# A change to a kernel

A Trainium2 kernel in raw Bass. Each change is traced through the code before it is run; then its result is given, and at the end why.

## The inputs

From the reference program:

~~~python
kernel_name = 'mk_adj_resnorm_d1_adj_r2_b901a1'
_drawn_inputs = setup_inputs
def setup_inputs(seed: int=0):
    np.random.seed(seed)
    _w = jnp.asarray
    def _rec_inputs():
        import jax
        import jax.numpy as jnp
        _gk = jax.random.key(seed)
        x = -1.394e-06 + 0.9999 * jax.random.normal(jax.random.fold_in(_gk, 1), (4096, 256), jnp.float32)
        _a = jax.random.bernoulli(jax.random.fold_in(_gk, 2), 0.000488281, (4096, 4096))
        _a = jnp.logical_or(_a, jnp.eye(4096, dtype=bool))
        adj = _a
        return (x, adj)
    x, adj = _rec_inputs()
    def _L0_gnn_setup():
        import jax, jax.numpy as jnp
        import numpy as np
        import math
        N = 4096
        D_IN = 256
        LOCAL_D = 256
        GLOBAL_D = 256
        key = jax.random.key(seed)
        ks = jax.random.split(key, 16)
        s = 1.0 / math.sqrt(D_IN)
        adj = jax.random.bernoulli(ks[0], 0.01, (N, N))
        adj = adj | jnp.eye(N, dtype=bool)
        return {'adj_matrix': adj, 'x': jax.random.normal(ks[1], (N, D_IN), jnp.float32), 'masked_x': jax.random.normal(ks[2], (N, D_IN), jnp.float32), 'Wlq': jax.random.normal(ks[3], (D_IN, LOCAL_D), jnp.float32) * s, 'Wlk': jax.random.normal(ks[4], (D_IN, LOCAL_D), jnp.float32) * s, 'Wlv': jax.random.normal(ks[5], (D_IN, D_IN), jnp.float32) * s, 'blv': jax.random.normal(ks[6], (D_IN,), jnp.float32) * 0.01, 'Wgq': jax.random.normal(ks[7], (D_IN, GLOBAL_D), jnp.float32) * s, 'Wgk': jax.random.normal(ks[8], (D_IN, GLOBAL_D), jnp.float32) * s, 'Wgv': jax.random.normal(ks[9], (D_IN, D_IN), jnp.float32) * s, 'bgv': jax.random.normal(ks[10], (D_IN,), jnp.float32) * 0.01, 'Wes': jax.random.normal(ks[11], (D_IN, 1), jnp.float32) * s, 'Wev': jax.random.normal(ks[12], (D_IN, D_IN), jnp.float32) * s, 'bev': jax.random.normal(ks[13], (D_IN,), jnp.float32) * 0.01}
    _L0_gnn_all = _L0_gnn_setup()
    _L0_gnn_in = {k: v for k, v in _L0_gnn_all.items() if k in ('masked_x', 'Wlq', 'Wlk', 'Wlv', 'blv', 'Wgq', 'Wgk', 'Wgv', 'bgv', 'Wes', 'Wev', 'bev')}
    del _L0_gnn_all
    return {'x': x, 'adj': adj, 'L0_gnn_masked_x': _L0_gnn_in['masked_x'], 'L0_gnn_Wlq': _L0_gnn_in['Wlq'], 'L0_gnn_Wlk': _L0_gnn_in['Wlk'], 'L0_gnn_Wlv': _L0_gnn_in['Wlv'], 'L0_gnn_blv': _L0_gnn_in['blv'], 'L0_gnn_Wgq': _L0_gnn_in['Wgq'], 'L0_gnn_Wgk': _L0_gnn_in['Wgk'], 'L0_gnn_Wgv': _L0_gnn_in['Wgv'], 'L0_gnn_bgv': _L0_gnn_in['bgv'], 'L0_gnn_Wes': _L0_gnn_in['Wes'], 'L0_gnn_Wev': _L0_gnn_in['Wev'], 'L0_gnn_bev': _L0_gnn_in['bev']}
def setup_inputs(seed=0):
    import zlib
    import numpy as np
    out = dict(_drawn_inputs(seed))
    spreads = {}
    factors = {'L0_gnn_blv': 8.0,
     'L0_gnn_Wgq': 8.0,
     'L0_gnn_Wgk': 8.0,
     'L0_gnn_Wgv': 24.336,
     'L0_gnn_bgv': 33.996,
     'L0_gnn_bev': 33.413}
    for name, (base, spread) in spreads.items():
        noise = np.random.default_rng([zlib.crc32(name.encode()), seed]).standard_normal(out[name].shape)
        drawn = base * np.exp(spread * noise) if base else spread * noise
        out[name] = jnp.asarray(drawn.astype(out[name].dtype))
    for name, factor in factors.items():
        out[name] = (out[name] * factor).astype(out[name].dtype)
    return out
~~~

## The kernel

This version passes the check below. Parts that the changes do not touch are left out, as marked.

~~~python
import numpy as np
import concourse.bass as bass
from concourse import mybir
from contextlib import ExitStack
F32 = mybir.dt.float32
F16 = mybir.dt.float16
I32 = mybir.dt.int32
U32 = mybir.dt.uint32
U16 = mybir.dt.uint16
U8 = mybir.dt.uint8
ALU = mybir.AluOpType
ACT = mybir.ActivationFunctionType
AX = mybir.AxisListType
N = 4096
D = 256
P = 128
H = D // P
TILES = N // P
GROUP = 512
GROUPS = N // GROUP
CHUNKS = GROUP // P
MASKED = -1000000000.0
UNLISTED = -1.0e30
SURE = 9.0e8
SCALE = 1.0 / 16.0
EPS = 1e-05
G = 8
NG = TILES // G
PAIRS = TILES // 2
WORDS = 256
SLOTS = 16
LEVELS = 2
LISTED = GROUP - P
LC = LISTED // P
CENTRE = 2048.0
EXPONENT = 0x7F800000
STEPS_OF_GROUP = 53
AHEAD = 4
EARLY = 6
ROWS = 8
def build(nc, x, adj, masked_x, Wlq, Wlk, Wlv, blv, Wgq, Wgk, Wgv, bgv, Wes, Wev, bev, out):
    ctx = ExitStack()
    with ctx:
        def sb(name, shape, dt=F32):
            return ctx.enter_context(nc.sbuf_tensor(name, shape, dt))
        def sem(name):
            return ctx.enter_context(nc.semaphore(name))
# ... lines 48 to 61 left out
        A = sb("A", [P, H, D])
# ... lines 63 to 71 left out
        before = sb("before", [P, P])
# ... lines 73 to 105 left out
        R = sb("R", [P, G, SLOTS + 2], F16)
# ... lines 107 to 114 left out
        x_own = [carve[:, (ROWS + i) * D:(ROWS + i + 1) * D] for i in range(ROWS)]
        x_list = [carve[:, (2 * ROWS + LC * i) * D:(2 * ROWS + LC * (i + 1)) * D].rearrange("p (c d) -> p c d", c=LC)
                  for i in range(AHEAD)]
        adj_first = [carve[:, (2 * ROWS + 8 * i) * D:(2 * ROWS + 8 * (i + 1)) * D].bitcast(U8).rearrange("p (j n) -> p j n", j=2)
                     for i in range(2)]
        TT_early = [sb(f"TT_early{i}", [P, D]) for i in range(EARLY - 1)]
        E_early = [x_all[:, 2 * i:2 * i + 2, :].rearrange("p t d -> p (t d)")[:, 0:D + 2] for i in range(EARLY - 3)]
        mT = sb("mT", [P, H, P])
        TT = [sb(f"TT{i}", [P, H * P]) for i in range(2)]
        idx_t = [sb(f"idx_t{i}", [P, LC], U32) for i in range(AHEAD)]
        E = [sb(f"E{i}", [P, D + 2]) for i in range(AHEAD)]
        em = [sb(f"em{i}", [P, 1]) for i in range(2)]
        bias = [sb(f"bias{i}", [P, GROUP]) for i in range(2)]
        S = [sb(f"S{i}", [P, GROUP]) for i in range(2)]
        PT = [sb(f"PT{i}", [P, CHUNKS, P]) for i in range(2)]
        stT = [sb(f"stT{i}", [3, P]) for i in range(2)]
        OT = [sb(f"OT{i}", [P, H, P]) for i in range(2)]
        mT_early = [halves(S[i // 2][:, i % 2 * D:(i % 2 + 1) * D]) if i < 4 else PT[0][:, (i - 4) * H:(i - 3) * H, :] for i in range(EARLY)]
        mx = [sb(f"mx{i}", [P, 1]) for i in range(2)]
        negm = [sb(f"negm{i}", [P, 1]) for i in range(AHEAD)]
        st = [sb(f"st{i}", [P, 8]) for i in range(AHEAD)]
        acc = [sb(f"acc{i}", [P, D]) for i in range(2)]
        acc2 = [sb(f"acc2{i}", [P, D]) for i in range(2)]
        y = [sb(f"y{i}", [P, D]) for i in range(2)]
        o_t = [sb(f"o_t{i}", [P, D]) for i in range(2)]
        stats = [sb(f"stats{i}", [P, 6]) for i in range(2)]
        mv = [sb(f"mv{i}", [P, 2]) for i in range(2)]
        ve = [sb(f"ve{i}", [P, 1]) for i in range(2)]
        rstd = [sb(f"rstd{i}", [P, 1]) for i in range(2)]
        bank = [ctx.enter_context(nc.psum_tensor(f"bank{i}", [P, 512], F32)) for i in range(8)]
        S_ = {}
        def s(name):
            if name not in S_:
                S_[name] = sem("s_" + name)
            return S_[name]
        for n in ("w w1 x const gconst own zeroed or1 or2 or3 code top decode counts offs R masks G idx "
                  "wT wTc prod prodc xsum passed_v passed_p mTp mT TTp TT Ep E em stp stT "
                  "idxc bias xTp xT Sp Sm negm exp PTp PT OTp OT Wp ep acc y st pw norm verdict verdictp").split():
            s(n)
        nW = 10 * 16
        def loaded(name, t, buf, of, dmas=1):
            return 16 * dmas // of * (t - buf) + 16 * dmas
        for i in range(2):
            s(f"out{i}")
        for i in range(4):
            s(f"adj{i}")
            s(f"x{i}")
        for i in range(AHEAD):
            s(f"gath{i}")
        for i in range(ROWS):
            s(f"rows{i}")
        LEAD = 4
        LAG = 2
        def TT_of(t, k):
            return TT_early[t] if isinstance(t, int) and t < EARLY - 1 else TT[k % 2]
        def E_of(t, k):
            return E_early[t] if isinstance(t, int) and t < EARLY - 3 else E[k % AHEAD]
        def early(t):
            return isinstance(t, int) and t < EARLY
        def tile(t):
            return not isinstance(t, int) or 0 <= t < TILES
        def listed(g):
            return not isinstance(g, int) or g < NG
        def some_wait(n):
            return not isinstance(n, int) or n > 0
        def schedule(eng, step):
            for j in range(G):
                step(0, j - LEAD, j, (j + G - LEAD) % G)
            with eng.Fori(1, NG - 1) as g:
                for j in range(G):
                    step(g, G * g + (j - LEAD), j, (j + G - LEAD) % G)
            for j in range(G + LEAD + LAG):
                step(NG - 1, G * (NG - 1) - LEAD + j, j, (j + G - LEAD) % G)
        block_ctx = nc.Block()
        block = block_ctx.__enter__()
        @block.sync
        def _(sp):
            def load_pair(p, buf):
                sp.dma_start((adj_p + adj_first)[buf][:, :, :], adj[bass.ts(p, 2 * P), :].rearrange("(j p) n -> p j n", p=P)).then_inc(s(f"adj{buf}"), 16)
            def rows_in(t, r):
                sp.dma_start(m_row[r], masked_x[bass.ts(t, P), :]).then_inc(s(f"rows{r}"), 16)
                sp.dma_start(x_own[r], x[bass.ts(t, P), :]).then_inc(s(f"rows{r}"), 16)
            load_pair(0, 0)
            for name, a in (("wlq", Wlq), ("wlk", Wlk), ("wgq", Wgq)):
                sp.dma_start(w[name][:, :, :], half(a)).then_inc(s("w1"), 16)
            load_pair(1, 1)
            for t in range(EARLY):
                rows_in(t, t)
            load_pair(2, 2)
            load_pair(3, 3)
            for q in range(4):
                ts = slice(q * TILES // 4, (q + 1) * TILES // 4)
                sp.dma_start(x_all[:, ts, :], rows(x)[:, ts, :]).then_inc(s(f"x{q}"), 16)
            for name, a in (("wlv", Wlv), ("wgk", Wgk), ("wgv", Wgv)):
                sp.dma_start(w[name][:, :, :], half(a)).then_inc(s("w"), 16)
            sp.dma_start(wevx[:, :, 0:D], half(Wev)).then_inc(s("w"), 16)
            sp.dma_start(wevx[:, :, D + 1:D + 2], half(Wes), allow_slow_non_contiguous=True).then_inc(s("w"), 16)
            for i, a in ((1, bev), (2, blv)):
                sp.dma_start(three[i:i + 1, :], a.rearrange("(a n) -> a n", a=1)).then_inc(s("w"), 16)
            for b, a in ((blv_b, blv), (bev_b, bev), (bgv_b, bgv)):
                sp.dma_start(b[:, 0:D], a.rearrange("(a n) -> a n", a=1).broadcast_to([P, D])).then_inc(s("w"), 16)
            def step(g, t, j, k):
                if tile(t + 5) and not early(t + 5):
                    if some_wait(t - 2):
                        sp.wait_ge(s("norm"), t - 2)
                    rows_in(t + 5, (k + 5) % ROWS)
                first = (g + 1) * (G // 2)
                if listed(g + 1) and j == 0:
                    sp.wait_ge(s("or1"), first)
                    load_pair(first, 0)
                    load_pair(first + 1, 1)
                elif listed(g + 1) and j < G // 2 - 1:
                    sp.wait_ge(s("or1"), first + j)
                    load_pair(first + j + 1, (j + 1) % 2)
                if tile(t - 2):
                    sp.wait_ge(s("norm"), t - 1)
                    sp.dma_start(out[bass.ts(t - 2, P), :], o_t[k % 2][:, :]).then_inc(s(f"out{k % 2}"), 16)
            schedule(sp, step)
            for b in range(2):
                sp.wait_ge(s(f"out{b}"), 8 * TILES)
        @block.gpsimd
        def _(pool):
            g_ = nc.gpsimd
            g_.memset(ident[:, :], 0.0).then_inc(s("gconst"), 1)
            g_.memset(ones[:, :], 1.0).then_inc(s("gconst"), 1)
            g_.memset(zero_blk[:, :], 0).then_inc(s("gconst"), 1)
            g_.iota(word_row[:, :], [[1, WORDS]], base=0, channel_multiplier=0, allow_small_or_imprecise_dtypes=True).then_inc(s("gconst"), 1)
            pool.wait_ge(s("gconst"), 4)
            def own_block(p, j, buf):
                t = 2 * p + j
                a = (adj_p + adj_first)[buf]
                blk = a[:, j, bass.ts(t, P)]
                g_.tensor_copy(one(mask_own[:, bass.ts(t, 1), :]), blk).then_inc(s("own"), 1)
                pool.wait_ge(s("own"), t + 1)
                pool.sem_inc(s("passed_p"), 1)
                g_.tensor_copy(a[:, j, :].bitcast(U32)[:, bass.ts(t, P // 4)], zero_blk[:, :]).then_inc(s("zeroed"), 1)
            def own_blocks(p, buf, first=False):
                pool.wait_ge(s(f"adj{buf}"), 16 if first else loaded("adj", p - 2, buf, 2))
                pool.sem_inc(s("passed_p"), 1)
                for j in range(2):
                    own_block(p, j, buf)
            own_blocks(0, 0, first=True)
            g_.affine_select(out=ident[:, :], in_=ident[:, :], compare_op=ALU.not_equal, fill=1.0,
                             base=0, pattern=[[-1, P]], channel_multiplier=1).then_inc(s("const"), 1)
            g_.affine_select(out=before[:, :], in_=ones[:, :], compare_op=ALU.is_gt, fill=0.0,
                             base=0, pattern=[[1, P]], channel_multiplier=-1).then_inc(s("const"), 1)
# ... lines 261 to 263 left out
            g_.iota(place_row[:, :], [[1, LISTED]], base=0, channel_multiplier=0, allow_small_or_imprecise_dtypes=True).then_inc(s("const"), 1)
            g_.iota(place_col[:, :, :], [[0, G], [P, LC], [0, 2]], base=0, channel_multiplier=1, allow_small_or_imprecise_dtypes=True).then_inc(s("const"), 1)
            g_.iota(slot_row[:, :], [[1, SLOTS // 2]], base=0, channel_multiplier=0, allow_small_or_imprecise_dtypes=True).then_inc(s("const"), 1)
            for p in range(1, G // 2):
                own_blocks(p, p, first=True)
            for i in range(2):
                pool.wait_ge(s(f"x{2 * i}"), 16)
                pool.wait_ge(s(f"x{2 * i + 1}"), 16)
                g_.tensor_tensor(x_all[:, 16 * i:16 * i + 8, :], x_all[:, 16 * i:16 * i + 8, :], x_all[:, 16 * i + 8:16 * i + 16, :], ALU.add).then_inc(s("xsum"), 1)
            def step(g, t, j, k):
                if tile(t + 3):
                    r = (k + 3) % AHEAD
                    if j:
                        pool.wait_ge(s("idx"), g + 1)
                    if some_wait(t):
                        pool.wait_ge(s("OTp"), t)
                    pool.sem_inc(s("passed_p"), 1)
                    g_.tensor_copy(idx_t[r][:, :], one(idx_all[:, bass.ts(t + 3, 1), :])).then_inc(s("idxc"), 1)
                    pool.wait_ge(s("idxc"), t + 4)
                    pool.sem_inc(s("passed_p"), 1)
                    for c in range(LC):
                        g_.indirect_dma_start(out=x_list[r][:, c, :], out_offset=None, in_=x,
                                              in_offset=bass.IndirectOffsetOnAxis(ap=idx_t[r][:, c:c + 1], axis=0),
                                              bounds_check=N - 1).then_inc(s(f"gath{r}"), 16)
                if tile(t - 1):
                    b = (k + 1) % 2
                    pool.wait_ge(s("st"), 2 * t)
                    g_.tensor_tensor(ve[b][:, :], mv[b][:, 1:2], eps_col[:, :], ALU.add).then_inc(s("pw"), 1)
                    pool.wait_ge(s("pw"), 2 * t - 1)
                    g_.tensor_tensor(rstd[b][:, :], ve[b][:, :], power[:, :], ALU.pow).then_inc(s("pw"), 1)
                if listed(g + 1) and j < G // 2:
                    own_blocks((g + 1) * (G // 2) + j, j % 2)
            schedule(pool, step)
        @block.scalar
        def _(act):
            a_ = nc.scalar
            for i, k in enumerate(("wlq", "wlk", "wgq")):
                act.wait_ge(s("wT"), i + 1)
                a_.copy(wT[k][:, :, :], halves(bank[5 + i][:, :])).then_inc(s("wTc"), 1)
            act.wait_ge(s("prod"), 1)
            a_.mul(A[:, :, :], halves(bank[3][:, :]), SCALE).then_inc(s("prodc"), 1)
            for t in range(EARLY):
                act.wait_ge(s("mTp"), t + 1)
                a_.copy(mT_early[t], halves(bank[6][:, 0:H * P])).then_inc(s("mT"), 1)
                act.wait_ge(s("TTp"), t + 1)
                a_.copy(TT_of(t, t)[:, :], bank[6][:, 0:H * P]).then_inc(s("TT"), 1)
            act.wait_ge(s("prod"), 2)
            for h in range(H):
                a_.copy(xbarB[:, h, :], bank[1 + h][:, 0:1].broadcast_to([P, P])).then_inc(s("prodc"), 1)
            act.wait_ge(s("prod"), 3)
            a_.copy(gKT[:, :], bank[3][:, 0:H]).then_inc(s("prodc"), 1)
            act.wait_ge(s("prod"), 4)
            a_.copy(three[0:1, :], bank[0][0:1, 0:D]).then_inc(s("prodc"), 1)
            a_.copy(gV_b[:, :], bank[0][:, 0:D]).then_inc(s("prodc"), 1)
            act.wait_ge(s("prod"), 5)
            act.wait_ge(s("w"), nW)
            a_.mul(wevx[:, :, D], bank[4][:, 0:H], SCALE).then_inc(s("prodc"), 1)
            for t in range(EARLY):
                act.wait_ge(s("Ep"), t + 1)
                a_.copy(E_of(t, t)[:, :], bank[6][:, 0:D + 2]).then_inc(s("E"), 1)
            def step(g, t, j, k):
                if tile(t + 2):
                    b = k % 2
                    if some_wait(t + 1):
                        act.wait_ge(s("Sm"), t + 1)
                    else:
                        act.wait_ge(s("masks"), G)
                    a_.activation(bias[b][:, 0:P], one(mask_own[:, bass.ts(t + 2, 1), :]), ACT.Copy, scale=-UNLISTED, bias=UNLISTED).then_inc(s("bias"), 1)
                    a_.activation(bias[b][:, P:GROUP], one(mask_list[:, bass.ts(t + 2, 1), :]), ACT.Copy, scale=-UNLISTED, bias=UNLISTED).then_inc(s("bias"), 1)
                if tile(t + 2) and not early(t + 2):
                    act.wait_ge(s("mTp"), t + 3)
                    a_.copy(mT[:, :, :], halves(bank[6][:, 0:H * P])).then_inc(s("mT"), 1)
                if tile(t):
                    act.wait_ge(s("stp"), t + 1)
                    a_.copy(stT[k % 2][:, :], bank[4][0:3, 2 * P:3 * P]).then_inc(s("stT"), 1)
                if tile(t + 1):
                    r = (k + 1) % AHEAD
                    b = (k + 1) % 2
                    act.wait_ge(s("negm"), t + 2)
                    a_.activation(S[b][:, :], S[b][:, :], ACT.Exp, bias=negm[r][:, 0:1], accum_out=st[r][:, 2:3]).then_inc(s("exp"), 1)
                    a_.activation(st[r][:, 0:2], E_of(t + 1, k + 1)[:, D:D + 2], ACT.Exp, bias=negm[r][:, 0:1]).then_inc(s("exp"), 1)
                if tile(t + 2):
                    b = k % 2
                    for h in range(H):
                        act.wait_ge(s("xTp"), 2 * (t + 2) + h + 1)
                        a_.copy(xT[b][:, h, :], bank[h][:, :]).then_inc(s("xT"), 1)
                if tile(t + 2) and not early(t + 2):
                    b = k % 2
                    act.wait_ge(s("TTp"), t + 3)
                    a_.copy(TT[b][:, :], bank[6][:, 0:H * P]).then_inc(s("TT"), 1)
                if tile(t):
                    b = k % 2
                    act.wait_ge(s("OTp"), t + 1)
                    a_.copy(OT[b][:, :, :], halves(bank[4][:, 0:H * P])).then_inc(s("OT"), 1)
                if tile(t + 2) and not early(t + 2):
                    act.wait_ge(s("Ep"), t + 3)
                    if some_wait(t - 1):
                        act.wait_ge(s("acc"), t - 1)
                    a_.copy(E[(k + 2) % AHEAD][:, :], bank[6][:, 0:D + 2]).then_inc(s("E"), 1)
            schedule(act, step)
        @block.vector
        def _(dve):
            v_ = nc.vector
            def pack(g, i):
                if True:
                    p = g * (G // 2) + i
                    a = (adj_first[i - 2] if isinstance(g, int) and g == 0 and i >= 2 else adj_p[i % 2])[:, :, :].bitcast(U32)
                    dve.wait_ge(s("zeroed"), 2 * p + 2)
                    v_.scalar_tensor_tensor(or1[:, :, :], a[:, :, 512:1024], 4, a[:, :, 0:512],
                                            ALU.logical_shift_left, ALU.bitwise_or).then_inc(s("or1"), 1)
                    dve.wait_ge(s("or1"), p + 1)
                    v_.scalar_tensor_tensor(or2[:, :, :], or1[:, :, 256:512], 2, or1[:, :, 0:256],
                                            ALU.logical_shift_left, ALU.bitwise_or).then_inc(s("or2"), 1)
                    dve.wait_ge(s("or2"), p + 1)
                    v_.scalar_tensor_tensor(or3[:, :, :], or2[:, :, 128:256], 1, or2[:, :, 0:128],
                                            ALU.logical_shift_left, ALU.bitwise_or).then_inc(s("or3"), 1)
                    dve.wait_ge(s("or3"), p + 1)
                    v_.scalar_tensor_tensor(code[:, :, :], or3[:, :, :].bitcast(U16), 256.0,
                                            word_row[:, :].unsqueeze(1).broadcast_to([P, 2, WORDS]),
                                            ALU.mult, ALU.add).then_inc(s("code"), 1)
                    dve.wait_ge(s("code"), p + 1)
                    dve.sem_inc(s("passed_v"), 1)
                    for j in range(2):
                        for h in range(2):
                            v_.max(top[:, 2 * i + j, h * 8:h * 8 + 8], code[:, j, h * P:(h + 1) * P]).then_inc(s("top"), 1)
            flat = lambda a: a.rearrange("p t s -> p (t s)")
            def decode(g):
                base = g * STEPS_OF_GROUP
                dve.wait_ge(s("top"), (g + 1) * 2 * G)
                v_.tensor_copy(topi[:, :], flat(top[:, :, :])).then_inc(s("decode"), 1)
                dve.wait_ge(s("decode"), base + 1)
                v_.tensor_scalar(word_i[:, :], topi[:, :], 8, None, ALU.logical_shift_right).then_inc(s("decode"), 1)
                v_.tensor_scalar(place2[:, :], topi[:, :], 255, 1, ALU.bitwise_and, ALU.logical_shift_left).then_inc(s("decode"), 1)
                dve.wait_ge(s("decode"), base + 2)
                v_.tensor_scalar(bits[:, 0, :], word_i[:, :], 2.0, None, ALU.mult).then_inc(s("decode"), 1)
                for l in range(LEVELS):
                    dve.wait_ge(s("decode"), base + 4 + 2 * l)
                    v_.tensor_scalar(high[:, l, :], bits[:, l, :].bitcast(I32), EXPONENT, None, ALU.bitwise_and).then_inc(s("decode"), 1)
                    dve.wait_ge(s("decode"), base + 5 + 2 * l)
                    v_.tensor_tensor(bits[:, l + 1, :], bits[:, l, :], high[:, l, :].bitcast(F32), ALU.subtract).then_inc(s("decode"), 1)
                k = 4 + 2 * LEVELS
                dve.wait_ge(s("decode"), base + k)
                raw = bits[:, 0:LEVELS, :].bitcast(I32)
                v_.tensor_scalar(kx[:, :, :], raw, 14, 0xE00, ALU.logical_shift_right, ALU.bitwise_and).then_inc(s("decode"), 1)
                v_.tensor_scalar(ku[:, :, :], raw, 26, 1, ALU.logical_shift_right, ALU.bitwise_and).then_inc(s("decode"), 1)
                v_.tensor_scalar(kv[:, :, :], bits[:, 0:LEVELS, :], 1.0, None, ALU.min).then_inc(s("decode"), 1)
                dve.wait_ge(s("decode"), base + k + 2)
                v_.tensor_tensor(high[:, :, :], kx[:, :, :], ku[:, :, :], ALU.bitwise_or).then_inc(s("decode"), 1)
                dve.wait_ge(s("decode"), base + k + 4)
                v_.tensor_tensor(kx[:, :, :], high[:, :, :], place2[:, :].unsqueeze(1).broadcast_to([P, LEVELS, G * SLOTS]), ALU.bitwise_or).then_inc(s("decode"), 1)
                dve.wait_ge(s("decode"), base + k + 5)
                v_.scalar_tensor_tensor(cand[:, :, :], kx[:, :, :], 1.0, kv[:, :, :], ALU.add, ALU.mult).then_inc(s("decode"), 1)
            def compact(g):
                base, k = g * STEPS_OF_GROUP, 14
                dve.wait_ge(s("decode"), base + k)
                dve.sem_inc(s("passed_v"), 1)
# ... lines 420 to 481 left out
            def scores(t, b, r, Et):
# ... lines 483 to 485 left out
                dve.wait_ge(s("Sp"), t + 1)
                if some_wait(t - 1):
                    dve.wait_ge(s("PTp"), t - 1)
                dve.sem_inc(s("passed_v"), 1)
# ... lines 490 to 494 left out
            def p_transposed(t, b):
                dve.wait_ge(s("PTp"), t + 1)
                v_.tensor_copy(PT[b][:, :, :], bank[3][:, :].rearrange("p (c q) -> p c q", c=CHUNKS)).then_inc(s("PT"), 1)
            def epilogue(t, j, Et):
                b, r, q = j % 2, j % AHEAD, j % ROWS
                dve.wait_ge(s("exp"), 2 * t + 2)
                v_.reduce_sum(st[r][:, 3:4], st[r][:, 0:3], axis=AX.X).then_inc(s("ep"), 1)
# ... lines 502 to 504 left out
                dve.wait_ge(s("Wp"), t + 1)
                v_.scalar_tensor_tensor(acc[b][:, :], Et[:, 0:D], st[r][:, 1:2], bank[5][:, 0:D], ALU.mult, ALU.add).then_inc(s("acc"), 1)
                dve.wait_ge(s("acc"), t + 1)
                dve.wait_ge(s("ep"), 3 * t + 3)
                dve.wait_ge(s(f"rows{q}"), loaded("rows", t, q, ROWS, 2))
                v_.scalar_tensor_tensor(acc2[b][:, :], acc[b][:, :], st[r][:, 4:5], m_row[q], ALU.mult, ALU.max).then_inc(s("y"), 1)
                dve.wait_ge(s("y"), 2 * t + 1)
                v_.tensor_tensor(y[b][:, :], acc2[b][:, :], x_own[q], ALU.add).then_inc(s("y"), 1)
# ... lines 513 to 518 left out
            def normalise(t, b):
                dve.wait_ge(s("pw"), 2 * t + 2)
                if some_wait(t - 1):
                    dve.wait_ge(s(f"out{b}"), 8 * (t - b))
                v_.tensor_scalar(o_t[b][:, :], y[b][:, :], mv[b][:, 0:1], rstd[b][:, :], ALU.subtract, ALU.mult).then_inc(s("norm"), 1)
            def step(g, t, j, k):
                if tile(t):
                    p_transposed(t, k % 2)
                if tile(t + 1):
                    scores(t + 1, (k + 1) % 2, (k + 1) % AHEAD, E_of(t + 1, k + 1))
                if tile(t - 2):
                    normalise(t - 2, k % 2)
                if tile(t - 1):
                    epilogue(t - 1, (k + 7) % ROWS, E_of(t - 1, k + 3))
                if j == 0 and some_wait(g):
                    select(g)
                if listed(g + 1):
                    if 1 <= j <= G // 2:
                        pack(g + 1, j - 1)
                    elif j == G - 3:
                        decode(g + 1)
                    elif j == G - 2:
                        compact(g + 1)
                    elif j == G - 1:
                        masks(g + 1)
# ... lines 544 to 554 left out
        def _(pe):
# ... lines 556 to 571 left out
            def starts(g):
                pe.wait_ge(s("counts"), g + 1)
                t_.matmul(bank[7][:, 0:G], before[:, :], n_row[:, :], start=True, stop=True)
                t_.matmul(bank[7][:, G:2 * G], ones[:, :], n_row[:, :], start=True, stop=True).then_inc(s("offs"), 1)
            def slots(g):
                pe.wait_ge(s("R"), g + 1)
                pe.wait_ge(s("masks"), g * G + G)
                for t in range(G):
                    for c in range(LC):
                        o = (t * LC + c) * 20
                        last = t_.matmul(bank[7][:, o:o + SLOTS + 2],
                                         one(mask_list[:, bass.ts(g * G + t, 1), c * P:(c + 1) * P]),
                                         R[:, t, :], start=True, stop=True)
                last.then_inc(s("G"), 1)
            def masked_transposed(t, q):
                pe.wait_ge(s(f"rows{q}"), loaded("rows", t, q, ROWS, 2))
                if some_wait(t):
                    pe.wait_ge(s("TT" if early(t) else "E"), t)
                for h in range(H):
                    ins = t_.transpose(bank[6][:, h * P:(h + 1) * P], m_row[q][:, h * P:(h + 1) * P], ident[:, :])
                ins.then_inc(s("mTp"), 1)
            def masked_keys(t, mT=mT):
                pe.wait_ge(s("mT"), t + 1)
                for o in range(H):
                    for h in range(H):
                        ins = t_.matmul(bank[6][:, o * P:(o + 1) * P], A[:, h, o * P:(o + 1) * P], mT[:, h, :],
                                        start=(h == 0), stop=(h == H - 1))
                ins.then_inc(s("TTp"), 1)
            def masked_values(t, mT=mT):
                if early(t) and t:
                    pe.wait_ge(s("E"), t)
                else:
                    pe.wait_ge(s("TT"), EARLY if early(t) else t + 1)
                for h in range(H):
                    ins = t_.matmul(bank[6][:, 0:D + 2], mT[:, h, :], wevx[:, h, :], start=(h == 0), stop=(h == H - 1))
                ins.then_inc(s("Ep"), 1)
            for t in range(EARLY):
                masked_transposed(t, t)
                masked_keys(t, mT_early[t])
            for i in range(2):
                pe.wait_ge(s("xsum"), i + 1)
                for t in range(8):
                    for h in range(H):
                        last = t_.matmul(bank[1 + h][:, 0:1], x_all[:, 16 * i + t, h * P:(h + 1) * P], mean_col[:, :],
                                         start=(i + t == 0), stop=(i + t == 8))
                if i == 0:
                    starts(0)
            last.then_inc(s("prod"), 1)
            slots(0)
            pe.wait_ge(s("w"), nW)
            pe.wait_ge(s("prodc"), 3)
            for c in range(H):
                for h in range(H):
                    last = t_.matmul(bank[3][:, c:c + 1], w["wgk"][:, h, c * P:(c + 1) * P], xbarB[:, h, 0:1],
                                     start=(h == 0), stop=(h == H - 1))
            last.then_inc(s("prod"), 1)
            for h in range(H):
                t_.matmul(bank[0][:, 0:D], xbarB[:, h, :], w["wgv"][:, h, :], start=(h == 0), stop=False)
            t_.matmul(bank[0][:, 0:D], ones[0:1, :], bgv_b[0:1, :], start=False, stop=True).then_inc(s("prod"), 1)
            pe.wait_ge(s("prodc"), 4)
            for h in range(H):
                for c in range(H):
                    last = t_.matmul(bank[4][:, h:h + 1], wT["wgq"][:, c, h * P:(h + 1) * P], gKT[:, c:c + 1],
                                     start=(c == 0), stop=(c == H - 1))
            last.then_inc(s("prod"), 1)
            pe.wait_ge(s("prodc"), 7)
            for t in range(EARLY):
                masked_values(t, mT_early[t])
            def step(g, t, j, k):
                if tile(t):
                    b = k % 2
                    pe.wait_ge(s("exp"), 2 * t + 1)
                    if some_wait(t):
                        pe.wait_ge(s("PT"), t)
                    for c in range(CHUNKS):
                        ins = t_.transpose(bank[3][:, c * P:(c + 1) * P], S[b][:, c * P:(c + 1) * P], ident[:, :])
                    ins.then_inc(s("PTp"), 1)
                if tile(t + 1):
                    b = (k + 1) % 2
                    pe.wait_ge(s("TT"), t + 2)
                    pe.wait_ge(s("xT"), 2 * t + 4)
                    if some_wait(t + 1):
                        pe.wait_ge(s("Sm"), t + 1)
                    for h in range(H):
                        ins = t_.matmul(bank[2][:, :], TT_of(t + 1, k + 1)[:, h * P:(h + 1) * P], xT[b][:, h, :], start=(h == 0), stop=(h == H - 1))
                    ins.then_inc(s("Sp"), 1)
                if tile(t - 1):
                    pe.wait_ge(s("OT"), t)
                    pe.wait_ge(s("stT"), t)
                    if some_wait(t - 1):
                        pe.wait_ge(s("acc"), t - 1)
                    t_.matmul(bank[5][:, 0:D], stT[(k + 1) % 2][:, :], three[:, :], start=True, stop=False)
                    for h in range(H):
                        ins = t_.matmul(bank[5][:, 0:D], OT[(k + 1) % 2][:, h, :], w["wlv"][:, h, :], start=False, stop=(h == H - 1))
                    ins.then_inc(s("Wp"), 1)
                if tile(t):
                    pe.wait_ge(s("exp"), 2 * t + 2)
                    t_.transpose(bank[4][0:3, 2 * P:3 * P], st[k % AHEAD][:, 0:3], ident[:, :]).then_inc(s("stp"), 1)
                if tile(t + 2):
                    q, r = (k + 2) % ROWS, (k + 2) % AHEAD
                    if not early(t + 2):
                        masked_transposed(t + 2, q)
                    pe.wait_ge(s(f"gath{r}"), loaded("gath", t + 2, r, AHEAD, LC))
                    for h in range(H):
                        if some_wait(t + 2):
                            pe.wait_ge(s("xT"), 2 * t + h + 3)
                        t_.transpose(bank[h][:, 0:P], x_own[q][:, h * P:(h + 1) * P], ident[:, :])
                        for c in range(LC):
                            ins = t_.transpose(bank[h][:, (c + 1) * P:(c + 2) * P], x_list[r][:, c, h * P:(h + 1) * P], ident[:, :])
                        ins.then_inc(s("xTp"), 1)
                    if not early(t + 2):
                        masked_keys(t + 2)
                if j == G - 1 and listed(g + 1):
                    starts(g + 1)
                elif j == 0 and some_wait(g):
                    slots(g)
                if tile(t):
                    q, r, b = k, k % AHEAD, k % 2
                    pe.wait_ge(s("PT"), t + 1)
                    pe.wait_ge(s("stT"), t + 1)
                    for h in range(H):
                        t_.matmul(bank[4][:, h * P:(h + 1) * P], x_own[q][:, h * P:(h + 1) * P], PT[b][:, 0, :], start=True, stop=False)
                        for c in range(LC):
                            ins = t_.matmul(bank[4][:, h * P:(h + 1) * P], x_list[r][:, c, h * P:(h + 1) * P], PT[b][:, c + 1, :],
                                            start=False, stop=(c == LC - 1))
                    ins.then_inc(s("OTp"), 1)
                if tile(t + 2) and not early(t + 2):
                    masked_values(t + 2)
            schedule(pe, step)
            pe.wait_ge(s("verdict"), 4)
            t_.matmul(bank[7][:, 0:1], ones[:, :], verdict[:, 3:4], start=True, stop=True).then_inc(s("verdictp"), 1)
        block_ctx.__exit__(None, None, None)
        xT_all = area[:, :, :]
        Sg = mask_list[:, :, :].rearrange("p t n -> p (t n)").bitcast(F32)[:, 0:N]
        adj_g = adj_p[0][:, 0, :]
        Eg = or1[:, :, :].rearrange("p j n -> p (j n)").bitcast(F32)[:, 0:D + 2]
        Og = adj_p[0][:, 1, 0:4 * D].bitcast(F32)
        m_g, mT_g, TT_g, PT_g, OT_g, st_g = S[0][:, 0:D], mT, TT[0], PT, OT[0], st[0]
        acc_g, acc2_g, y_g, o_g, mv_g, rstd_g, ve_g, stats_g = acc[0], acc2[0], y[0], o_t[0], mv[0], rstd[0], ve[0], stats[0]
        for n in ("x adj m fill mTp mT TTp TT Ep E S Sm nmax exp PTp PT PV Ox OTp OT O y pw norm out xtp xtc chain".split()):
            s("g_" + n)
        gblock = ctx.enter_context(nc.Block())
        @gblock.sync
        def _(sp):
            general = sp.value_load(general_i[0:1, 0:1], min_val=0, max_val=P)
            with sp.If(general != 0):
                for q in range(4):
                    ts = slice(q * TILES // 4, (q + 1) * TILES // 4)
                    sp.dma_start(x_all[:, ts, :], rows(x)[:, ts, :]).then_inc(s("g_x"), 16)
                sp.dma_start(adj_g, adj[0:P, :]).then_inc(s("g_adj"), 16)
                sp.dma_start(m_g, masked_x[0:P, :]).then_inc(s("g_m"), 16)
                with sp.Fori(1, TILES) as t:
                    sp.wait_ge(s("g_Sm"), t * GROUPS)
                    sp.dma_start(adj_g, adj[bass.ts(t, P), :]).then_inc(s("g_adj"), 16)
                    sp.wait_ge(s("g_norm"), t)
                    sp.dma_start(out[bass.ts(t - 1, P), :], o_g[:, :]).then_inc(s("g_out"), 16)
                    sp.wait_ge(s("g_out"), 16 * t)
                    sp.dma_start(m_g, masked_x[bass.ts(t, P), :]).then_inc(s("g_m"), 16)
                sp.wait_ge(s("g_norm"), TILES)
                sp.dma_start(out[(TILES - 1) * P:N, :], o_g[:, :]).then_inc(s("g_out"), 16)
                sp.wait_ge(s("g_out"), 16 * TILES)
        @gblock.gpsimd
        def _(pool):
            g_ = nc.gpsimd
            general = pool.value_load(general_i[0:1, 0:1], min_val=0, max_val=P)
            with pool.If(general != 0):
                g_.memset(Sg, MASKED).then_inc(s("g_fill"), 1)
                with pool.Fori(0, TILES) as t:
                    pool.wait_ge(s("g_y"), 4 * t + 4)
                    g_.tensor_tensor(ve_g[:, :], mv_g[:, 1:2], eps_col[:, :], ALU.add).then_inc(s("g_pw"), 1)
                    pool.wait_ge(s("g_pw"), 2 * t + 1)
                    g_.tensor_tensor(rstd_g[:, :], ve_g[:, :], power[:, :], ALU.pow).then_inc(s("g_pw"), 1)
                    pool.wait_ge(s("g_PTp"), t * GROUPS + GROUPS)
                    pool.sem_inc(s("passed_p"), 1)
                    g_.memset(Sg, MASKED).then_inc(s("g_fill"), 1)
        @gblock.scalar
        def _(act):
            a_ = nc.scalar
            general = act.value_load(general_i[0:1, 0:1], min_val=0, max_val=P)
            with act.If(general != 0):
                with act.Fori(0, TILES // 2) as c:
                    act.wait_ge(s("g_xtp"), c + 1)
                    a_.copy(xT_all[:, :, bass.ts(c, 2 * P)], halves(bank[6][:, :])).then_inc(s("g_xtc"), 1)
                with act.Fori(0, TILES) as t:
                    act.wait_ge(s("g_mTp"), t + 1)
                    a_.copy(mT_g[:, :, :], halves(bank[0][:, 0:D])).then_inc(s("g_mT"), 1)
                    act.wait_ge(s("g_TTp"), t + 1)
                    a_.copy(TT_g[:, :], bank[1][:, 0:D]).then_inc(s("g_TT"), 1)
                    act.wait_ge(s("g_nmax"), t + 1)
                    a_.activation(Sg, Sg, ACT.Exp, bias=st_g[:, 6:7], accum_out=st_g[:, 0:1]).then_inc(s("g_exp"), 1)
                    a_.activation(st_g[:, 1:3], Eg[:, D:D + 2], ACT.Exp, bias=st_g[:, 6:7]).then_inc(s("g_exp"), 1)
                    for g in range(1, GROUPS, 2):
                        act.wait_ge(s("g_PTp"), t * GROUPS + g + 1)
                        a_.copy(PT_g[1][:, :, :], bank[2 + g % 2][:, :].rearrange("p (c q) -> p c q", c=CHUNKS)).then_inc(s("g_PT"), 1)
                    act.wait_ge(s("g_OTp"), t + 1)
                    a_.copy(OT_g[:, :, :], halves(bank[0][:, 0:D])).then_inc(s("g_OT"), 1)
        @gblock.vector
        def _(dve):
            v_ = nc.vector
            general = dve.value_load(general_i[0:1, 0:1], min_val=0, max_val=P)
            with dve.If(general != 0):
                with dve.Fori(0, TILES) as t:
                    dve.wait_ge(s("g_Ep"), t + 1)
                    v_.tensor_copy(Eg, bank[7][:, 0:D + 2]).then_inc(s("g_E"), 1)
                    dve.wait_ge(s("g_fill"), t + 1)
                    dve.wait_ge(s("g_adj"), 16 * t + 16)
                    for g in range(GROUPS):
                        dve.wait_ge(s("g_S"), t * GROUPS + g + 1)
                        dve.sem_inc(s("passed_v"), 1)
                        v_.copy_predicated(Sg[:, g * GROUP:(g + 1) * GROUP], adj_g[:, g * GROUP:(g + 1) * GROUP],
                                           bank[4 + g % 2][:, :]).then_inc(s("g_Sm"), 1)
                    dve.wait_ge(s("g_Sm"), (t + 1) * GROUPS)
                    v_.reduce_max(st_g[:, 3:4], Sg, axis=AX.X).then_inc(s("g_chain"), 1)
                    dve.wait_ge(s("g_E"), t + 1)
                    v_.reduce_max(st_g[:, 5:6], Eg[:, D:D + 2], axis=AX.X).then_inc(s("g_chain"), 1)
                    dve.wait_ge(s("g_chain"), 8 * t + 2)
                    v_.tensor_scalar(st_g[:, 6:7], st_g[:, 3:4], st_g[:, 5:6], -1.0, ALU.max, ALU.mult).then_inc(s("g_nmax"), 1)
                    for g in range(0, GROUPS, 2):
                        dve.wait_ge(s("g_PTp"), t * GROUPS + g + 1)
                        v_.tensor_copy(PT_g[0][:, :, :], bank[2 + g % 2][:, :].rearrange("p (c q) -> p c q", c=CHUNKS)).then_inc(s("g_PT"), 1)
                    dve.wait_ge(s("g_PV"), (t + 1) * GROUPS)
                    v_.tensor_copy(Og, bank[6][:, 0:D]).then_inc(s("g_Ox"), 1)
                    dve.wait_ge(s("g_exp"), 2 * t + 2)
                    v_.reduce_sum(st_g[:, 7:8], st_g[:, 0:3], axis=AX.X).then_inc(s("g_chain"), 1)
                    dve.wait_ge(s("g_chain"), 8 * t + 3)
                    v_.reciprocal(st_g[:, 4:5], st_g[:, 7:8]).then_inc(s("g_chain"), 1)
                    v_.tensor_tensor(acc_g[:, :], Eg[:, 0:D], bev_b[:, 0:D], ALU.add).then_inc(s("g_chain"), 1)
                    dve.wait_ge(s("g_O"), t + 1)
                    dve.wait_ge(s("g_chain"), 8 * t + 5)
                    v_.scalar_tensor_tensor(acc2_g[:, :], acc_g[:, :], st_g[:, 2:3], bank[7][:, 0:D], ALU.mult, ALU.add).then_inc(s("g_chain"), 1)
                    dve.wait_ge(s("g_chain"), 8 * t + 6)
                    v_.scalar_tensor_tensor(acc_g[:, :], gV_b[:, :], st_g[:, 1:2], acc2_g[:, :], ALU.mult, ALU.add).then_inc(s("g_chain"), 1)
                    dve.wait_ge(s("g_chain"), 8 * t + 7)
                    v_.scalar_tensor_tensor(acc2_g[:, :], blv_b[:, :], st_g[:, 0:1], acc_g[:, :], ALU.mult, ALU.add).then_inc(s("g_chain"), 1)
                    dve.wait_ge(s("g_chain"), 8 * t + 8)
                    dve.wait_ge(s("g_m"), 16 * t + 16)
                    v_.scalar_tensor_tensor(acc_g[:, :], acc2_g[:, :], st_g[:, 4:5], m_g, ALU.mult, ALU.max).then_inc(s("g_y"), 1)
                    dve.wait_ge(s("g_y"), 4 * t + 1)
                    v_.tensor_tensor(y_g[:, :], acc_g[:, :], one(x_all[:, bass.ts(t, 1), :]), ALU.add).then_inc(s("g_y"), 1)
                    dve.wait_ge(s("g_y"), 4 * t + 2)
                    dve.sem_inc(s("passed_v"), 1)
                    v_.bn_stats(stats_g[:, :], y_g[:, :]).then_inc(s("g_y"), 1)
                    dve.wait_ge(s("g_y"), 4 * t + 3)
                    dve.sem_inc(s("passed_v"), 1)
                    v_.bn_aggr(mv_g[:, :], stats_g[:, :]).then_inc(s("g_y"), 1)
                    dve.wait_ge(s("g_pw"), 2 * t + 2)
                    v_.tensor_scalar(o_g[:, :], y_g[:, :], mv_g[:, 0:1], rstd_g[:, :], ALU.subtract, ALU.mult).then_inc(s("g_norm"), 1)
        @gblock.tensor
        def _(pe):
            t_ = nc.tensor
            general = pe.value_load(general_i[0:1, 0:1], min_val=0, max_val=P)
            with pe.If(general != 0):
# ... lines 824 to 833 left out
                with pe.Fori(0, TILES) as t:
# ... lines 835 to 855 left out
                    def transposes(g):
                        if g >= 2:
                            pe.wait_ge(s("g_PT"), t * GROUPS + g - 1)
                        for c in range(CHUNKS):
                            k = g * GROUP + c * P
                            last = t_.transpose(bank[2 + g % 2][:, c * P:(c + 1) * P], Sg[:, k:k + P], ident[:, :])
                        last.then_inc(s("g_PTp"), 1)
                    def products(g):
                        pe.wait_ge(s("g_PT"), t * GROUPS + g + 1)
                        for c in range(CHUNKS):
                            last = t_.matmul(bank[6][:, 0:D], PT_g[g % 2][:, c, :], x_all[:, g * CHUNKS + c, 0:D],
                                             start=(g == 0 and c == 0), stop=(g == GROUPS - 1 and c == CHUNKS - 1))
                        last.then_inc(s("g_PV"), 1)
                    pe.wait_ge(s("g_exp"), 2 * t + 1)
# ... lines 870 to 882 left out
_INS = ["x", "adj", "L0_gnn_masked_x", "L0_gnn_Wlq", "L0_gnn_Wlk", "L0_gnn_Wlv", "L0_gnn_blv", "L0_gnn_Wgq",
        "L0_gnn_Wgk", "L0_gnn_Wgv", "L0_gnn_bgv", "L0_gnn_Wes", "L0_gnn_Wev", "L0_gnn_bev"]
def kernel(**inputs):
# ... lines 886 to 889 left out
    for name in _INS:
        a = np.ascontiguousarray(inputs[name])
        arrays[f"in_{name}"] = a
        args.append(nc.dram_tensor(f"in_{name}", a.shape, mybir.dt.from_np(a.dtype), kind="ExternalInput").ap())
    args.append(nc.dram_tensor("out_rows", (N, D), F32, kind="ExternalOutput").ap())
    build(nc, *args)
    r = run_bass_kernel_spmd(nc, [arrays], core_ids=[0])
    return r.results[0]["out_rows"]
~~~

## The check

Each version is built for the chip and then run in the instruction-level simulator with its race detector on. The run must end, and the outputs must be finite and agree with the reference within bounds. A version can fail by a data race, a semaphore race, a deadlock, NaN or inf, wrong values, a read of memory that it has not written, or a refusal by the build. The simulator fills memory that was never written with NaN and refuses most reads of bytes that still belong to an earlier tile.

## Change 1, to the kernel above

~~~diff
--- before.py
+++ after.py
@@ -169,6 +169,10 @@
             return TT_early[t] if isinstance(t, int) and t < EARLY - 1 else TT[k % 2]
         def E_of(t, k):
             return E_early[t] if isinstance(t, int) and t < EARLY - 3 else E[k % AHEAD]
+        def values_of(t):
+            if isinstance(t, int) and t < EARLY - 2:
+                return {-2: [3], -1: [4, 5]}.get(t, [])
+            return [t + 2] if tile(t + 2) else []
         def early(t):
             return isinstance(t, int) and t < EARLY
         def tile(t):
@@ -198,9 +202,9 @@
             for name, a in (("wlq", Wlq), ("wlk", Wlk), ("wgq", Wgq)):
                 sp.dma_start(w[name][:, :, :], half(a)).then_inc(s("w1"), 16)
             load_pair(1, 1)
+            load_pair(2, 2)
             for t in range(EARLY):
                 rows_in(t, t)
-            load_pair(2, 2)
             load_pair(3, 3)
             for q in range(4):
                 ts = slice(q * TILES // 4, (q + 1) * TILES // 4)
@@ -318,7 +322,7 @@
             act.wait_ge(s("prod"), 5)
             act.wait_ge(s("w"), nW)
             a_.mul(wevx[:, :, D], bank[4][:, 0:H], SCALE).then_inc(s("prodc"), 1)
-            for t in range(EARLY):
+            for t in range(EARLY - 3):
                 act.wait_ge(s("Ep"), t + 1)
                 a_.copy(E_of(t, t)[:, :], bank[6][:, 0:D + 2]).then_inc(s("E"), 1)
             def step(g, t, j, k):
@@ -355,11 +359,11 @@
                     b = k % 2
                     act.wait_ge(s("OTp"), t + 1)
                     a_.copy(OT[b][:, :, :], halves(bank[4][:, 0:H * P])).then_inc(s("OT"), 1)
-                if tile(t + 2) and not early(t + 2):
-                    act.wait_ge(s("Ep"), t + 3)
-                    if some_wait(t - 1):
-                        act.wait_ge(s("acc"), t - 1)
-                    a_.copy(E[(k + 2) % AHEAD][:, :], bank[6][:, 0:D + 2]).then_inc(s("E"), 1)
+                for v in values_of(t):
+                    act.wait_ge(s("Ep"), v + 1)
+                    if some_wait(v - 3):
+                        act.wait_ge(s("acc"), v - 3)
+                    a_.copy(E[v % AHEAD if isinstance(v, int) else (k + 2) % AHEAD][:, :], bank[6][:, 0:D + 2]).then_inc(s("E"), 1)
             schedule(act, step)
         @block.vector
         def _(dve):
@@ -635,7 +639,7 @@
                                      start=(c == 0), stop=(c == H - 1))
             last.then_inc(s("prod"), 1)
             pe.wait_ge(s("prodc"), 7)
-            for t in range(EARLY):
+            for t in range(EARLY - 3):
                 masked_values(t, mT_early[t])
             def step(g, t, j, k):
                 if tile(t):
@@ -695,8 +699,8 @@
                             ins = t_.matmul(bank[4][:, h * P:(h + 1) * P], x_list[r][:, c, h * P:(h + 1) * P], PT[b][:, c + 1, :],
                                             start=False, stop=(c == LC - 1))
                     ins.then_inc(s("OTp"), 1)
-                if tile(t + 2) and not early(t + 2):
-                    masked_values(t + 2)
+                for v in values_of(t):
+                    masked_values(v, mT_early[v] if early(v) else mT)
             schedule(pe, step)
             pe.wait_ge(s("verdict"), 4)
             t_.matmul(bank[7][:, 0:1], ones[:, :], verdict[:, 3:4], start=True, stop=True).then_inc(s("verdictp"), 1)
~~~

### Trace

1. Hunks in diff order.
 - `values_of(t)` is added. For integer t below 4 it gives [3] at t=-2, [4, 5] at t=-1 and [] otherwise. For any other t it gives [t+2] when that is a tile.
 - sync: `load_pair(2, 2)` moves ahead of the six `rows_in`. It touches `adj_first[0]` and semaphore `adj2`.
 - scalar, before the schedule: the E copies run for t=0..2 instead of 0..5. This touches bank 6, `E_early` and semaphores `Ep`, `E`.
 - scalar, in the step: the E copy loops over `values_of(t)`, waits `Ep` v+1 and `acc` v-3, and writes `E[v % AHEAD]`.
 - tensor, before the schedule: `masked_values` runs for t=0..2.
 - tensor, in the step: `masked_values(v, mT_early[v] or mT)` runs over the same list.

2. Which tiles get values, and in what order? `schedule` starts with integers t=-4..3 for g=0. That gives none, none, 3, then 4 and 5, then none for t=0..3. The loop over g starts at t = 8-4 = 4, which is symbolic there, so `isinstance` fails and the list is [t+2] = 6 onward. The last group starts at t=20 and ends at t=33; t=29 gives 31, and t=30 gives 32, which `tile` rejects. Together with 0, 1, 2 up front, every tile 0..31 appears once and in order, the same on scalar and tensor. The counts of `Ep` and `E` therefore stay one per tile.

3. Load order. `adj_first[0]` covers `carve` from row 2*ROWS = 16 up to 24, in units of D. `m_row` itself is in an unseen line; `x_own` takes units 8 to 15 and `rows_in(t, t)` fills 0..5 of each. `x_own` does not meet 16..23. The `adj2` wait on gpsimd is `16 if first`, met by that one DMA, and each pair has its own semaphore. Only the issue order of independent DMAs on sync changes, so this hunk closes.

4. Do the delayed operands survive? `mT_early[3]` is the right half of `S[1]`. `mT_early[4]` and `mT_early[5]` are the four chunks of `PT[0]`. The writer of `S[1]` is `scores(1)` on vector in step t=0, behind `dve.wait_ge(s("Sp"), t + 1)` with t=1, so Sp>=2. Tensor issues that Sp matmul in its own step 0, after `masked_values(3)` of step -2. The Trainium skill's TensorE page says matmuls start and complete in program order, so Sp=2 implies the read is over. The first writer of `PT[0]` is `p_transposed(0)`, which waits PTp>=1. Those transposes come in tensor step 0, after values 4 and 5 of step -1. Both operands are intact.

5. Is `S[0]` still safe? `scores(0)` writes it in vector step -1, behind Sp>=1. Its last early readers are values 0 and 1, still issued before the schedule, and `prodc` 7 still precedes them. Safe.

6. Bank 6 handover. `masked_values(3)` has `early(t) and t`, so it waits E>=3. The three early copies give exactly 3. Value 4 waits E>=4, met by the scalar copy of 3 in step -2. Value 5 waits E>=5, which needs the scalar copy of 4. `masked_transposed(6)` waits E>=6. The handover is sound provided the scalar copies proceed.

7. Do they proceed? The scalar code is
 `act.wait_ge(s("Ep"), v + 1)`, then `if some_wait(v - 3): act.wait_ge(s("acc"), v - 3)`.
 For v=3, v-3=0 and `some_wait(0)` is false. After Ep>=4 the copy goes to `E[3]` and E becomes 4.
 For v=4, in step -1, v-3=1 and the wait is acc>=1. For v=5 it would be acc>=2. In the old code the smallest v through this path was 6, in step t=4, waiting for acc>=3.

8. Who raises `acc` to 1? The printed increment is in `epilogue`: `v_.scalar_tensor_tensor(acc[b][:, :], ...).then_inc(s("acc"), 1)`. `epilogue(t - 1)` first runs for tile 0 in vector step t=1. `epilogue` is partly left out (502-504 and 513-518), but its position in the step does not depend on those lines.

9. Can vector reach `epilogue(0)` while scalar sits in step -1? It needs Wp>=1. Tensor issues that Wp in step 1, after `pe.wait_ge(s("OT"), t)` with t=1, so OT>=1. OT is raised by scalar in step t=0, under `if tile(t)`, later on its queue than the copy of value 4. The Trainium skill describes ScalarE's queue as strict FIFO, so the blocked wait is not passed. The cycle is: scalar step -1 waits acc>=1, acc waits Wp, Wp waits OT, and OT sits behind scalar step -1.

10. A second route confirms it. Vector step 1 runs `scores(2)` before `epilogue(0)`, and that waits Sp>=3. The Sp matmul for tile 2 is in tensor step 1 with `pe.wait_ge(s("xT"), 2 * t + 4)` = 6. Scalar has copied xT for tiles 0 and 1 by step -1, count 4. Copies 5 and 6 belong to scalar step 0. So even an `acc` increment in the unseen part of `epilogue` would come too late.

11. How far do the others get? Tensor step -1 issues value 4 after E>=4, so Ep=5, then stops at E>=5 for value 5, since scalar never copies 4. Tensor never enters step 0, so PTp stays 0. Vector finishes its step -1, including `scores(0)`, and stops in `p_transposed(0)` at PTp>=1. Norm never rises, so sync stalls too. No engine holds an increment of `acc`.

12. Is the wait needed for data? E slots: tile 3 takes `E[3]`, 4 takes `E[0]`, 5 takes `E[1]`, while tiles 0..2 use `E_early`. Nobody reads `E[0]` before tile 4, so the acc>=1 wait guards no reader. It is nonetheless executed as written.

13. Anything that fails sooner? Until scalar step -1 the new accesses are value 3 and its copy, both ordered (steps 4 and 6). The operands have the same shapes and memories as before: `mT_early[v]` is [P, H, P] and the E copy is [P, D+2] from bank 6. The build has no new rule to meet, and no race or unwritten read was found ahead of the stop.

14. Weighing: the circular wait of steps 7 to 10 is fixed by program order and holds on every schedule. Nothing earlier competes with it. The forecast is a hang in the prologue of the first group, with scalar waiting for acc>=1 and tensor for E>=5.

Verdict before the run: it deadlocks (chance of passing: 2 in 100).

### Result

The version deadlocked.

~~~text
DeadlockException: Deadlock detected!
simulate(): machine quiescent with 24 timeline(s) still parked — deadlock:
  Core 0: PE waits for ACT, ACT waits for DVE, DVE waits for PE.
  The program has branches, so an instruction said to be still to come may never run.
  Core 0: PE is stuck at I-3725 (Matmult, kernel.py:610): s_E (Sem131) is 4 and must be >= 5. ACT I-1278 (TensorCopy, kernel.py:366) would add 1, but ACT is stuck at it; 19 more instru
~~~

## Trying a fix

Steps 7 to 10 found it: PE has `s_E` at 4 and needs 5, and ACT is stuck at the copy of tile 4 behind `acc`. A repair must drop this wait for tiles 4 and 5, whose slots have no earlier reader, as step 12 says of `E[0]`. The message is cut.

~~~diff
--- before.py
+++ after.py
@@ -362,5 +362,5 @@
                 for v in values_of(t):
                     act.wait_ge(s("Ep"), v + 1)
-                    if some_wait(v - 3):
+                    if not early(v) and some_wait(v - 3):
                         act.wait_ge(s("acc"), v - 3)
                     a_.copy(E[v % AHEAD if isinstance(v, int) else (k + 2) % AHEAD][:, :], bank[6][:, 0:D + 2]).then_inc(s("E"), 1)
~~~

Tiles 4 and 5 are the first users of `E[0]` and `E[1]`, since tiles 0 and 1 live in `E_early`. Without the wait, `E` reaches 6 in step -1 and tensor enters step 0. From tile 6 on, the `acc` wait stays as before and still protects reused slots. The counts do not change. The remaining risk is a hazard behind the hang, likely only in the left-out start of `scores`, where the wait on `E` should stand. Chance of passing: 88 in 100.

The patched version passed the check.

The run confirms that the ring is gone and that nothing behind it fails the check; the patched version was not run on a chip. The patch cures the fault and gives up neither an overlap nor a part of the change. "protects reused slots" from tile 6 on is inexact: tile 6 is first in `E[2]`, and reuse starts with tile 7 in `E[3]`. The forecast's risk in `scores` was a guess at left-out lines.

## Why change 1 failed

A wait holds everything behind it on its engine, so it may not ask for an increment that depends on a later step of that engine. The rule comes from the code, plus the Trainium skill's strict FIFO for ScalarE. Before the change, tiles 4 and 5 were copied ahead of the schedule with no `acc` wait, and the wait first applied to tile 6 in step 4. A chip would hang too (not run).

The trace in hindsight. Steps 7 to 9 decided it, and step 11 foretold where tensor stops. The result settles the cycle. Step 12's claim that the wait guards no reader fits the patched version, which passes without it for tiles 4 and 5. Steps 4 and 5 place the writes of `S` inside `scores`, partly left out, and step 3 leaves `m_row` unseen; the patched version keeps those hunks and the simulator accepts them together, though no run tested one alone.

To carry over. When work for early tiles moves from before a pipelined schedule into its lead-in steps, recompute each slot-reuse wait for the new tile numbers and check that its increment comes from a step the waiting engine need not first reach; a tile that is first in its slot, where nothing else used the slot's bytes earlier, needs no such wait.
